# Splitting the cross-attention input preparation (loads, mask shift, key-side operand split) out of stage B into its own stage M of the software pipeline

A Trainium2 kernel in raw Bass, reviewed for correctness before it was run.

## The reference

~~~python
import numpy as np
import jax
import jax.numpy as jnp
def _softmax(x, axis=-1):
    return jax.nn.softmax(x, axis=axis)
def _gelu(x):
    return jax.nn.gelu(x, approximate=True)
def _silu(x):
    return jax.nn.silu(x)
def _sigmoid(x):
    return jax.nn.sigmoid(x)
def _layernorm(x, axis=-1, eps=1e-05):
    m = jnp.mean(x, axis=axis, keepdims=True)
    v = jnp.var(x, axis=axis, keepdims=True)
    return (x - m) / jnp.sqrt(v + eps)
def _scatter_add(tgt, idx, src, axis=0):
    return tgt.at[idx].add(src)
def _segment_sum(src, seg, n):
    return jax.ops.segment_sum(src, seg, n)
kernel_name = 'mk_decoder_preln_d1_seqx_r8_92eac3'
def setup_inputs(seed: int=0):
    np.random.seed(seed)
    _w = jnp.asarray
    def _rec_inputs():
        import jax
        import jax.numpy as jnp
        _rk = jax.random.key(seed)
        x = 7.22e-05 + 1 * jax.random.normal(jax.random.fold_in(_rk, 1), (16, 256, 128), jnp.float32)
        _lenS = 256 - jax.random.randint(jax.random.fold_in(_rk, 7), (16,), 0, max(1, 256 // 4) + 1, jnp.int32)
        _lenS2 = 64 - jax.random.randint(jax.random.fold_in(_rk, 8), (16,), 0, max(1, 64 // 4) + 1, jnp.int32)
        _ctx_1024P = jax.random.normal(jax.random.fold_in(_rk, 11), (16, 16, 128), jnp.float32)
        _ctx_1024c = jax.random.dirichlet(jax.random.fold_in(_rk, 511), 0.3 * jnp.ones((16,), jnp.float32), (16, 64))
        _ctx_1024t = jnp.einsum('bsk,bkd->bsd', _ctx_1024c, _ctx_1024P)
        _ctx_1024t = _ctx_1024t * jax.lax.rsqrt(jnp.mean(jnp.square(_ctx_1024t)) + 1e-12) * 0.953939
        ctx_1024 = 4.13588e-05 + 0.999923 * (_ctx_1024t + 0.3 * jax.random.normal(jax.random.fold_in(_rk, 611), (16, 64, 128), jnp.float32))
        _validS = jnp.arange(256)[None, :] < _lenS[:, None]
        _validS2 = jnp.arange(64)[None, :] < _lenS2[:, None]
        _causal = jnp.tril(jnp.ones((256, 256), dtype=bool))
        mask_BxSxS2_ik1 = jnp.where(jnp.broadcast_to(_validS2[:, None, :], (16, 256, 64)), 1, 0).astype(jnp.int32)
        return (x, ctx_1024, mask_BxSxS2_ik1)
    x, ctx_1024, mask_BxSxS2_ik1 = _rec_inputs()
    def _L0_attn_setup():
        import jax, jax.numpy as jnp
        import numpy as np
        B, S, D_MODEL, H = (4, 256, 128, 16)
        D_K = D_MODEL // H
        key = jax.random.key(seed)
        kx, kq, kk, kv, ko = jax.random.split(key, 5)
        scale = 1.0 / np.sqrt(D_MODEL)
        return {'x': jax.random.normal(kx, (B, S, D_MODEL), dtype=jnp.float32), 'W_q': jax.random.normal(kq, (D_MODEL, D_MODEL), dtype=jnp.float32) * scale, 'W_k': jax.random.normal(kk, (D_MODEL, D_MODEL), dtype=jnp.float32) * scale, 'W_v': jax.random.normal(kv, (D_MODEL, D_MODEL), dtype=jnp.float32) * scale, 'W_out': jax.random.normal(ko, (D_MODEL, D_MODEL), dtype=jnp.float32) * scale}
    _L0_attn_all = _L0_attn_setup()
    _L0_attn_in = {k: v for k, v in _L0_attn_all.items() if k in ('W_q', 'W_k', 'W_v', 'W_out')}
    del _L0_attn_all
    def _L0_xattn_setup():
        import jax, jax.numpy as jnp
        import numpy as np
        B, T, D = (4, 256, 128)
        H, DK, DV = (16, 64, 64)
        key = jax.random.key(seed)
        ks = jax.random.split(key, 12)
        s = 0.02
        return {'query': jax.random.normal(ks[0], (B, T, D), jnp.float32), 'key': jax.random.normal(ks[1], (B, T, D), jnp.float32), 'value': jax.random.normal(ks[2], (B, T, D), jnp.float32), 'mask': jax.random.randint(ks[3], (B, T, T), 0, 2, jnp.int32), 'Wq': jax.random.normal(ks[4], (H * DK, D), jnp.float32) * s, 'bq': jnp.zeros((H * DK,), jnp.float32), 'Wk': jax.random.normal(ks[5], (H * DK, D), jnp.float32) * s, 'bk': jnp.zeros((H * DK,), jnp.float32), 'Wv': jax.random.normal(ks[6], (H * DV, D), jnp.float32) * s, 'bv': jnp.zeros((H * DV,), jnp.float32), 'Wo': jax.random.normal(ks[7], (D, H * DV), jnp.float32) * s, 'bo': jnp.zeros((D,), jnp.float32)}
    _L0_xattn_all = _L0_xattn_setup()
    _L0_xattn_in = {k: v for k, v in _L0_xattn_all.items() if k in ('Wq', 'bq', 'Wk', 'bk', 'Wv', 'bv', 'Wo', 'bo')}
    del _L0_xattn_all
    def _L0_ffn_setup():
        import jax, jax.numpy as jnp
        import numpy as np
        B, S, H = (4, 256, 128)
        D_FF = 4 * H
        NUM_EXPERTS = 8
        TOP_K = 2
        key = jax.random.key(seed)
        ks = jax.random.split(key, 6)
        scale = 0.02
        return {'hidden_states': jax.random.normal(ks[0], (B, S, H), dtype=jnp.float32), 'w_router': jax.random.normal(ks[1], (NUM_EXPERTS, H), dtype=jnp.float32) * scale, 'w1': jax.random.normal(ks[2], (NUM_EXPERTS, D_FF, H), dtype=jnp.float32) * scale, 'b1': jnp.zeros((NUM_EXPERTS, D_FF), dtype=jnp.float32), 'w2': jax.random.normal(ks[3], (NUM_EXPERTS, H, D_FF), dtype=jnp.float32) * scale, 'b2': jnp.zeros((NUM_EXPERTS, H), dtype=jnp.float32)}
    _L0_ffn_all = _L0_ffn_setup()
    _L0_ffn_in = {k: v for k, v in _L0_ffn_all.items() if k in ('w_router', 'w1', 'b1', 'w2', 'b2')}
    del _L0_ffn_all
    return {'x': x, 'ctx_1024': ctx_1024, 'mask_BxSxS2_ik1': mask_BxSxS2_ik1, 'L0_attn_W_q': _L0_attn_in['W_q'], 'L0_attn_W_k': _L0_attn_in['W_k'], 'L0_attn_W_v': _L0_attn_in['W_v'], 'L0_attn_W_out': _L0_attn_in['W_out'], 'L0_xattn_Wq': _L0_xattn_in['Wq'], 'L0_xattn_bq': _L0_xattn_in['bq'], 'L0_xattn_Wk': _L0_xattn_in['Wk'], 'L0_xattn_bk': _L0_xattn_in['bk'], 'L0_xattn_Wv': _L0_xattn_in['Wv'], 'L0_xattn_bv': _L0_xattn_in['bv'], 'L0_xattn_Wo': _L0_xattn_in['Wo'], 'L0_xattn_bo': _L0_xattn_in['bo'], 'L0_ffn_w_router': _L0_ffn_in['w_router'], 'L0_ffn_w1': _L0_ffn_in['w1'], 'L0_ffn_b1': _L0_ffn_in['b1'], 'L0_ffn_w2': _L0_ffn_in['w2'], 'L0_ffn_b2': _L0_ffn_in['b2']}
def reference(x, ctx_1024, mask_BxSxS2_ik1, L0_attn_W_q, L0_attn_W_k, L0_attn_W_v, L0_attn_W_out, L0_xattn_Wq, L0_xattn_bq, L0_xattn_Wk, L0_xattn_bk, L0_xattn_Wv, L0_xattn_bv, L0_xattn_Wo, L0_xattn_bo, L0_ffn_w_router, L0_ffn_w1, L0_ffn_b1, L0_ffn_w2, L0_ffn_b2):
    import jax
    import jax.numpy as jnp
    def _L0_attn_ref(x, W_q, W_k, W_v, W_out):
        import jax, jax.numpy as jnp
        import numpy as np
        B, S, D_MODEL, H = (4, 256, 128, 16)
        D_K = D_MODEL // H
        Bx, Sx, D = x.shape
        q = (x @ W_q.T).reshape(Bx, Sx, H, D_K).transpose(0, 2, 1, 3)
        k = (x @ W_k.T).reshape(Bx, Sx, H, D_K).transpose(0, 2, 1, 3)
        v = (x @ W_v.T).reshape(Bx, Sx, H, D_K).transpose(0, 2, 1, 3)
        scores = jnp.einsum('bhsd,bhtd->bhst', q, k) / jnp.sqrt(jnp.float32(D_K))
        attn = jax.nn.softmax(scores, axis=-1)
        out = jnp.einsum('bhst,bhtd->bhsd', attn, v)
        out = out.transpose(0, 2, 1, 3).reshape(Bx, Sx, D)
        return out @ W_out.T
    def _L0_xattn_ref(query, key, value, mask, Wq, bq, Wk, bk, Wv, bv, Wo, bo):
        import jax, jax.numpy as jnp
        import numpy as np
        B, T, D = (4, 256, 128)
        H, DK, DV = (16, 64, 64)
        b = query.shape[0]
        q = (query @ Wq.T + bq).reshape(b, -1, H, DK).transpose(0, 2, 1, 3)
        k = (key @ Wk.T + bk).reshape(b, -1, H, DK).transpose(0, 2, 1, 3)
        v = (value @ Wv.T + bv).reshape(b, -1, H, DV).transpose(0, 2, 1, 3)
        scores = jnp.einsum('bhqd,bhkd->bhqk', q, k) / jnp.sqrt(jnp.float32(DK))
        m = mask[:, None, :, :] == 0
        scores = jnp.where(m, jnp.float32(-1e+20), scores)
        attn = jax.nn.softmax(scores, axis=-1)
        attn = jnp.where(m, 0.0, attn)
        x = jnp.einsum('bhqk,bhkd->bhqd', attn, v)
        x = x.transpose(0, 2, 1, 3).reshape(b, -1, H * DV)
        return x @ Wo.T + bo
    def _L0_ffn_ref(hidden_states, w_router, w1, b1, w2, b2):
        import jax, jax.numpy as jnp
        import numpy as np
        B, S, H = (4, 256, 128)
        D_FF = 4 * H
        NUM_EXPERTS = 8
        TOP_K = 2
        Bc, Sc, Hc = hidden_states.shape
        E = w_router.shape[0]
        dtype = hidden_states.dtype
        router_logits = jnp.einsum('bsh,eh->bse', hidden_states, w_router)
        topk_values, topk_indices = jax.lax.top_k(router_logits, TOP_K)
        topk_weights = jax.nn.softmax(topk_values.astype(jnp.float32), axis=-1).astype(dtype)
        combine = jnp.sum(jax.nn.one_hot(topk_indices, E, dtype=dtype) * topk_weights[..., None], axis=-2)
        flat = hidden_states.reshape(-1, Hc)
        cw = combine.reshape(-1, E)
        mixed = jnp.zeros_like(flat)
        for e in range(E):
            h1 = jax.nn.gelu(flat @ w1[e].T + b1[e], approximate=False)
            mixed = mixed + cw[:, e:e + 1] * (h1 @ w2[e].T + b2[e])
        return mixed.reshape(Bc, Sc, Hc)
    x = x + _L0_attn_ref(_layernorm(x, axis=-1), L0_attn_W_q, L0_attn_W_k, L0_attn_W_v, L0_attn_W_out)
    x = x + _L0_xattn_ref(_layernorm(x, axis=-1), ctx_1024, ctx_1024, mask_BxSxS2_ik1, L0_xattn_Wq, L0_xattn_bq, L0_xattn_Wk, L0_xattn_bk, L0_xattn_Wv, L0_xattn_bv, L0_xattn_Wo, L0_xattn_bo)
    x = x + _L0_ffn_ref(_layernorm(x, axis=-1), L0_ffn_w_router, L0_ffn_w1, L0_ffn_b1, L0_ffn_w2, L0_ffn_b2)
    return x
_drawn_inputs = setup_inputs
def setup_inputs(seed=0):
    import zlib
    import numpy as np
    out = dict(_drawn_inputs(seed))
    spreads = {'L0_xattn_bq': (0.0, 0.8),
     'L0_xattn_bk': (0.0, 0.8),
     'L0_xattn_bv': (0.0, 0.1),
     'L0_xattn_bo': (0.0, 0.1),
     'L0_ffn_b1': (0.0, 0.474),
     'L0_ffn_b2': (0.0, 0.1)}
    factors = {'L0_xattn_Wq': 8.0, 'L0_xattn_Wk': 8.0}
    for name, (base, spread) in spreads.items():
        noise = np.random.default_rng([zlib.crc32(name.encode()), seed]).standard_normal(out[name].shape)
        drawn = base * np.exp(spread * noise) if base else spread * noise
        out[name] = jnp.asarray(drawn.astype(out[name].dtype))
    for name, factor in factors.items():
        out[name] = (out[name] * factor).astype(out[name].dtype)
    return out
~~~

## The kernel before

This version passed the check below.

Parts that the change does not touch are left out, as marked.

~~~python
from contextlib import ExitStack
import concourse.bass as bass
import concourse.mybir as mybir
import numpy as np
F32, F32R, BF16 = mybir.dt.float32, mybir.dt.float32r, mybir.dt.bfloat16
I32, U32 = mybir.dt.int32, mybir.dt.uint32
ALU, ACT, AX = mybir.AluOpType, mybir.ActivationFunctionType, mybir.AxisListType
P = 128
NB, S, D = 16, 256, 128
ST = S // P
NH, DK = 16, 8
T2, DX = 64, 64
NX = 16
NPAIR = NX // 2
NE, FF = 8, 512
FB = FF // P
NPIECE = 3
ROWS = NPIECE * NPIECE * DK
EPS = 1e-5
MASKED = -1e20
SCALE_A, SCALE_B = DK ** -0.5, DX ** -0.5
END = "end"
NBUF = 2
SUMS = 2
ORDER = [[x.split(":") for x in part.split()] for part in (
    "W:load0 L:load W:load1 W:const W:wqk L:norm W:ctx W:fold0 L:turn W:fold1 L:qk W:vectors L:parts "
    "W:rows W:fold_v0 W:fold_v1 W:bias W:key00 W:key01 W:key02 W:key03 W:value0 W:value1 W:value2 "
    "W:value3 W:store0 L:end | "
    "A:stacks W:key10 W:key11 L:load W:key12 A:v W:key13 L:norm W:value4 A:max0 W:value5 W:value6 L:turn "
    "W:value7 A:max1 W:store1 L:qk W:key20 L:parts W:key21 W:key22 A:max2 W:key23 A:max3 W:value8 A:max4 "
    "W:value9 A:max5 W:value10 A:max6 W:value11 W:store2 A:max7 W:key30 A:turn_max W:key31 A:key0 "
    "W:key32 A:key1 W:key33 W:value12 A:values0 W:value13 A:key2 W:value14 A:values1 W:value15 A:key3 "
    "W:store3 A:values2 A:key4 A:values3 A:key5 A:values4 A:key6 A:values5 A:key7 A:values6 A:values7 "
    "L:end A:end | "
    "W:experts A:stacks B:load L:load B:sums B:shift B:a A:v W:w1_0 B:normalise L:norm A:max0 L:turn B:turn W:w1_1 "
    "A:max1 L:qk L:parts B:project A:max2 W:w1_2 B:turn_x2 B:scores0 A:max3 B:scores1 A:max4 W:w1_3 "
    "A:max5 A:max6 A:max7 A:turn_max B:exp0 W:w1_b B:exp1 A:key0 A:key1 A:values0 B:turn_p00 W:w1_4 "
    "B:turn_p01 A:key2 A:values1 B:turn_p10 B:turn_p11 W:w1_5 A:key3 A:values2 A:key4 A:values3 "
    "B:times_u W:w1_6 B:norm3 A:key5 A:values4 A:key6 A:values5 W:w1_7 A:key7 A:values6 B:turn_x3 "
    "A:values7 L:end A:end B:end W:end | "
    "A:stacks B:load L:load B:sums B:shift B:a C:up0 A:v B:normalise C:route C:up1 L:norm A:max0 L:turn B:turn "
    "C:down0 A:max1 L:qk L:parts C:up2 B:project C:down1 A:max2 C:up3 B:turn_x2 C:down2 B:scores0 C:up4 "
    "C:down3 C:turn_cw A:max3 B:scores1 C:up5 A:max4 C:down4 C:bias2 A:max5 C:up6 A:max6 C:down5 A:max7 "
    "A:turn_max C:up7 C:down6 B:exp0 B:exp1 C:down7 C:end A:key0 A:key1 A:values0 B:turn_p00 B:turn_p01 "
    "A:key2 A:values1 B:turn_p10 B:turn_p11 A:key3 A:values2 A:key4 A:values3 B:times_u B:norm3 A:key5 "
    "A:values4 A:key6 A:values5 A:key7 A:values6 B:turn_x3 A:values7 L:end A:end B:end |"
    "B:load B:sums B:shift B:a C:up0 B:normalise C:route C:up1 B:turn C:down0 C:up2 B:project C:down1 "
    "C:up3 B:turn_x2 C:down2 B:scores0 C:up4 C:down3 C:turn_cw B:scores1 C:up5 C:down4 C:bias2 C:up6 "
    "C:down5 C:up7 C:down6 B:exp0 B:exp1 C:down7 C:end B:turn_p00 B:turn_p01 B:turn_p10 B:turn_p11 "
    "B:times_u B:norm3 B:turn_x3 B:end").split("|")]
class Done:
    def __init__(self, sem, lead, count):
        self.sem, self.lead, self.count = sem, lead, count
class Plan:
    LEAD = {"L": 3, "A": 2, "B": 1, "C": 0, "W": None}
    def __init__(self):
        self.per_batch, self.points, self.once_counts = {}, {}, {}
        self.start()
    def start(self):
        self.counts, self.queues = {}, {}
        return self.queues
    def name(self, point, done):
        self.points[point] = done
        return done
    def before(self, point):
        d = self.points.get(point)
        return d and Done(d.sem, d.lead - 1, d.count)
    def once(self, point):
        return self.points[point]
    def finish(self):
        for sem, n in self.counts.items():
            assert self.per_batch.setdefault(sem, n) == n, sem
    def step(self, engine, stage, make, after=(), sem=None, add=1, apart=False):
        sem = sem or f"{engine}_{stage}"
        counts = self.once_counts if stage == "W" else self.counts
        counts[sem] = counts.get(sem, 0) + add
        after = [d for a in after for d in (a if isinstance(a, list) else [a])]
        self.queues.setdefault(engine, []).append((after, make, sem, add, self.LEAD[stage], apart))
        return Done(sem, self.LEAD[stage], counts[sem])
    def dma(self, engine, stage, name, make, after=()):
        return self.step(engine, stage, make, after, f"dma_{name}", 16)
    def emit(self, eng, queue, sems, j, looped, spare=None):
        passed = {}
        for after, make, sem, add, lead, apart in queue:
            waits = 0
            for d in after:
                if d is None:
                    continue
                if d.lead is None:
                    if not looped and passed.get((d.sem, None), 0) < d.count:
                        passed[d.sem, None] = d.count
                        eng.wait_ge(sems[d.sem], d.count)
                    continue
# ... lines 94 to 103 left out
            if apart and looped and waits:
                eng.memset(spare, 0.0)
            make(eng, None if lead is None else j + lead).then_inc(sems[sem], add)
class Regions:
    def __init__(self, space):
        self.space, self.order = space, list(range(len(space)))
        self.last = [[] for _ in space]
    def start(self):
        self.order.sort()
        self.last = [[d if d.lead is None else Done(d.sem, d.lead - 1, d.count) for d in last] for last in self.last]
def layer_norm(plan, stage, x, out, stats, moments, rstd, half, after, free):
    def statistics(v, b):
        for n in range(ST):
            last = v.bn_stats(stats[:, n, :], x[:, n, :])
        return last
    def aggregate(v, b):
        for n in range(ST):
            last = v.bn_aggr(moments[:, n, :], stats[:, n, :])
        return last
    def normalise(v, b):
        for n in range(ST):
            last = v.tensor_scalar(out[:, n, :], x[:, n, :], moments[:, n, 0:1], rstd[:, n:n + 1],
                                   ALU.subtract, ALU.mult)
        return last
    t = plan.step("vector", stage, statistics, after)
    t = plan.step("vector", stage, aggregate, [t], apart=True)
    t = plan.step("vector", stage, lambda v, b: v.tensor_scalar(
        rstd[:, :], moments[:, :, 1], EPS, None, ALU.add), [t])
    t = plan.step("gpsimd", stage, lambda g, b: g.tensor_tensor(
        rstd[:, :], rstd[:, :], half[:, :], ALU.pow), [t, plan.once("minus half")])
    return plan.step("vector", stage, normalise, [t, *free])
def transpose_tiles(plan, stage, dst, src, ident, after):
    def make(pe, b):
        for n in range(ST):
            last = pe.transpose(dst[:, n * P:(n + 1) * P], src[:, n, :], ident[:, :])
# ... lines 139 to 146 left out
def build(nc, x, ctx_t, mask, attn_w, xq, xk, xv, xo, xbias, bo, w_router, w1, b1, w2, b2, out):
    stack = ExitStack()
    with stack:
        def sb(name, shape, dt=F32, at=stack):
            return at.enter_context(nc.sbuf_tensor(name, shape, dt))
        def psum(name, shape):
            return stack.enter_context(nc.psum_tensor(name, shape, F32))
        def dram(name, shape, dt):
            return nc.dram_tensor(name, shape, dt, kind="Internal").ap()
# ... lines 156 to 178 left out
def made_once(plan, sb, take, free_up, ones, twos, buffers, g):
# ... lines 180 to 197 left out
    r_f = w1_raw[0:NX, 0:2, :].rearrange("h a n -> h (a n)")
    def load(name, dst, src, after=()):
        return plan.name(name, plan.dma("sync", "W", name, lambda e, b: e.dma_start(dst, src), after))
    W = lambda engine, make, after=(): plan.step(engine, "W", make, after)
# ... lines 202 to 232 left out
    yield "ctx"
    def fold(q0, left, right, hi, lo, after):
        n, ps, free = take(twos)
        def make(pe, b):
            for k in range(4):
                for par in range(2):
# ... lines 239 to 319 left out
    GB = 4
    stored = [None] * len(buffers)
    fill = 0
    for g0 in range(0, NB, GB):
        k0 = fill % len(buffers)
        fill += 1
        buf, wait = buffers[k0], stored[k0]
        for h0 in range(0, NX, 4):
            n, ps, free = take(twos)
# ... lines 329 to 359 left out
        fill += 1
        buf, wait = buffers[k0], stored[k0]
        for k in range(GB):
            b0, par = g0 + k // 2 * 2, k % 2
# ... lines 364 to 372 left out
            t = W("vector", lambda v, b, k=k, par=par, buf=buf, ps=ps: v.tensor_tensor(
                buf[:, k, :], ps[:, :], u_bias[:, par, :], ALU.add), [t, *got_ub, wait])
            free_up(twos, n, t)
            if par:
# ... lines 377 to 395 left out
def main(nc, sb, big, small, g):
# ... lines 397 to 410 left out
    NPROB = 3
# ... lines 412 to 443 left out
    def sb_once(name, shape, dt=F32):
        if name not in made:
            made[name] = sb(name, shape, dt)
        return made[name]
    def take(regions, n=None):
        if n is None:
            n = regions.order[0]
# ... lines 451 to 455 left out
    def iteration(has, order, once=None):
# ... lines 457 to 459 left out
        last_of = {}
        def earlier(point, stage):
            assert point in last_of or stage not in has, point
            return last_of.get(point)
# ... lines 464 to 467 left out
        def stage_l():
            L = lambda engine, make, after=(): plan.step(engine, "L", make, after)
# ... lines 470 to 484 left out
            n, ps_qk, free = take_small()
            def project(pe, b):
                for c in range(2):
                    last = three_passes(pe, ps_qk[:, c * S:(c + 1) * S], g["wqk_hi"][:, c, :], g["wqk_lo"][:, c, :],
# ... lines 489 to 507 left out
        def stage_a():
            A = lambda engine, make, after=(): plan.step(engine, "A", make, after)
# ... lines 510 to 528 left out
            t_v = A("scalar", lambda a, b: a.activation(
                v_cols[:, :, :, 0:DK], ps_v[:, 0:ST * P].rearrange("p (m h d) -> p m h d", m=ST, h=NH),
                ACT.Copy), [t, prev("tensor")])
            free_small(n, t_v)
            yield "v"
            for m in range(ST):
                for h0 in range(0, NH, 4):
                    n, ps, free = take(twos)
                    def scores(pe, b, m=m, h0=h0, ps=ps):
                        for h in range(h0, h0 + 4):
                            last = pe.matmul(ps[:, (h - h0) * S:(h - h0 + 1) * S],
                                             q_stack[0:ROWS, h, m * P:(m + 1) * P], k_stack[0:ROWS, h, :],
                                             start=True, stop=True)
                        return last
                    t = A("tensor", scores, [t_st, free])
                    t_mx = A("vector", lambda v, b, m=m, h0=h0, ps=ps: v.tensor_reduce(
                        max_a[:, m, h0:h0 + 4], ps[:, :].rearrange("p (h t) -> p h t", h=4),
                        AX.X, ALU.max), [t])
                    free_up(twos, n, t_mx)
                    yield f"max{m * 4 + h0 // 4}"
            n, ps_m, free = take_small()
            def turn_max(pe, b):
                for m in range(ST):
                    last = pe.transpose(ps_m[0:NH, m * P:(m + 1) * P], max_a[:, m, :], ident[:, :])
                return last
            t = A("tensor", turn_max, [t_mx, free])
            t = A("vector", lambda v, b: v.tensor_scalar(
                max_parts[:, 0, :], ps_m[0:NH, 0:S], -1.0, None, ALU.mult), [t])
            t = A("vector", lambda v, b: v.scalar_tensor_tensor(
                max_rest[:, :], ps_m[0:NH, 0:S], -1.0, max_parts[:, 0, :], ALU.mult, ALU.subtract), [t])
            free_small(n, t)
            t = A("vector", lambda v, b: v.tensor_copy(max_parts[:, 1, :], max_rest[:, :]), [t])
            t = A("vector", lambda v, b: v.tensor_tensor(
                max_parts[:, 2, :], max_rest[:, :], max_parts[:, 1, :], ALU.subtract), [t])
            for k in range(NPIECE):
                t_m = plan.dma("sync", "A", "max_rows", lambda e, b, k=k: e.dma_start(
                    q_stack[ROWS + k:ROWS + k + 1, :, :], max_parts[:, k, :]), [t])
            yield "turn_max"
            t_exp, t_s = [None] * 8, [None] * 8
            t_pv = [None] * 8
            def by_key(u):
                h0, m = 4 * (u // ST), u % ST
                n, ps, free = take(twos)
                def make(pe, b):
                    for h in range(h0, h0 + 4):
                        last = pe.matmul(ps[:, (h - h0) * S:(h - h0 + 1) * S],
                                         k_stack[0:ROWS + NPIECE, h, m * P:(m + 1) * P],
                                         q_stack[0:ROWS + NPIECE, h, :], start=True, stop=True)
                    return last
                t_s[u] = A("tensor", make, [t_m, free])
                t_exp[u] = A("scalar", lambda a, b: a.activation(
                    probs[u % NPROB][:, :, :].rearrange("p h s -> p (h s)"), ps[:, :], ACT.Exp, scale=SCALE_A),
                    [t_s[u], t_pv[u - NPROB] if u >= NPROB else None])
                free_up(twos, n, t_exp[u])
            def times_v(u, sums, free):
                h0, m = 4 * (u // ST), u % ST
                def make(pe, b):
                    for h in range(h0, h0 + 4):
                        j = h - h0
                        last = pe.matmul(sums[32 * j:32 * j + 32, (h0 // 4) * S:(h0 // 4 + 1) * S],
                                         v_cols[:, m, h, :], probs[u % NPROB][:, j, :],
                                         start=(m == 0), stop=(m == ST - 1))
                    return last
                t_pv[u] = A("tensor", make, [t_exp[u], t_v, free])
            by_key(0)
            yield "key0"
            by_key(1)
            yield "key1"
            n, sums, free = take(twos, SUMS)
            for u in range(8):
                times_v(u, sums, free)
                yield f"values{u}"
                if u + 2 < 8:
                    by_key(u + 2)
                    yield f"key{u + 2}"
        def stage_b():
            B = lambda engine, make, after=(): plan.step(engine, "B", make, after)
            prev = lambda engine: Done(f"{engine}_B", 0, END)
            stored = [plan.once(f"{x} stored{k}") for x in "au" for k in range(4)]
            got_a = plan.dma("sync", "B", "a_in", lambda e, b: e.dma_start(a_b, g["a_all"][b]),
                             [plan.before("a parts"), *stored])
            got_r = plan.dma("sync", "B", "r_in", lambda e, b: e.dma_start(
                r_b[:, :, :].rearrange("p h t -> p (h t)"), g["r_all"][b].partition_broadcast(P)),
                [plan.before("shift"), plan.once("r stored")])
            got_mask = plan.dma("sync", "B", "mask_in", lambda e, b: e.dma_start(
                mask_i[:, :, :], g["mask"][b].rearrange("(n p) t -> p n t", p=P)), [plan.before("mask")])
            got_u = plan.dma("sync", "B", "u_in", lambda e, b: e.dma_start(
                u_b[:, :, :], g["u_all"][b].rearrange("p (q d) -> p q d", d=D)), [plan.before("times u"), *stored])
            got_x = plan.dma("sync", "B", "x_keep", lambda e, b: e.dma_start(
                x_keep[:, :, :], g["x"][b].rearrange("(n p) d -> p n d", p=P)), [plan.before("x2")])
            yield "load"
            t = B("scalar", lambda a, b: a.activation(
                o_cols[:, :, :].rearrange("p q s -> p (q s)"), big[SUMS][:, :], ACT.Copy), [Done("tensor_A", 1, END)])
            t_o = t
            free_up(twos, SUMS, t)
            yield "sums"
            t_mk = B("vector", lambda v, b: v.tensor_scalar(
                mask_neg[:, :, :], mask_i[:, :, :], 0.0, MASKED / SCALE_B, ALU.is_equal, ALU.mult), [got_mask])
            plan.name("mask", t_mk)
            t = B("vector", lambda v, b: v.tensor_reduce(any_b[:, :], mask_neg[:, :, :], AX.X, ALU.max), [t_mk])
            t_any = B("vector", lambda v, b: v.tensor_scalar(
                any_b[:, :], any_b[:, :], 0.0, None, ALU.is_equal), [t])
            for m in range(ST):
                t_sh = B("gpsimd", lambda e, b, m=m: e.tensor_tensor(
                    shift[:, m, :, :], r_b[:, :, :], mask_neg[:, m, :].unsqueeze(1).to_broadcast([P, NX, T2]), ALU.add),
                    [t_mk, got_r, plan.before("masked")])
            plan.name("shift", t_sh)
            yield "shift"
            t_ah = B("vector", lambda v, b: v.tensor_copy(a_hi[:, :], a_b), [got_a, plan.before("scores")])
            t_ap = plan.name("a parts", B("gpsimd", lambda e, b: e.tensor_tensor(
                a_lo[:, :], a_b, f32(a_hi[:, :]), ALU.subtract), [t_ah, plan.before("scores")]))
            yield "a"
            for m in range(ST):
                n, ps, free = take_small()
                def turn(pe, b, ps=ps, m=m):
                    for q in range(4):
                        last = pe.transpose(ps[:, q * P:(q + 1) * P], o_cols[:, q, m * P:(m + 1) * P], ident[:, :])
                    return last
                t1 = B("tensor", turn, [t_o, free])
                cols = ps[:, :].rearrange("p (h w) -> p h w", w=32)
                t2 = B("vector", lambda v, b, m=m, cols=cols: v.reciprocal(rec_a[:, m, :], cols[:, :, DK]), [t1])
                t_at = B("vector", lambda v, b, m=m, cols=cols: v.tensor_tensor(
                    attn[:, m, :, :], cols[:, :, 0:DK], rec_a[:, m, :].unsqueeze(2).to_broadcast([P, NH, DK]),
                    ALU.mult), [t2])
                free_small(n, t_at)
            yield "normalise"
            n, ps1, free = take_small()
            t = transpose_tiles(plan, "B", ps1, attn[:, :, :, :].rearrange("p m h d -> p m (h d)"), ident,
                                [t_at, free])
            t = B("scalar", lambda a, b: a.activation(attn_t[:, :], ps1[:, 0:S], ACT.Copy), [t])
            free_small(n, t)
            yield "turn"
            n, ps2, free = take_small()
            def project(pe, b):
                for m in range(ST):
                    last = pe.matmul(ps2[:, m * P:(m + 1) * P], attn_t[:, m * P:(m + 1) * P], g["wv_wo"][:, 1, :],
                                     start=True, stop=True)
                return last
            t = B("tensor", project, [t, free])
            t = B("vector", lambda v, b: v.tensor_tensor(
                x2[:, :, :], ps2[:, 0:S].rearrange("p (m d) -> p m d", m=ST), x_keep[:, :, :], ALU.add),
                [t, got_x])
            plan.name("x2", t)
            free_small(n, t)
            t_bo = B("gpsimd", lambda e, b: e.tensor_tensor(
                x2_bo[:, :, :], x2[:, :, :], g["bo_all"][:, :].unsqueeze(1).to_broadcast([P, ST, D]), ALU.add), [t, plan.once("bo_in")])
            t_n = layer_norm(plan, "B", x2, xn2, stats_b, moments_b, rstd_b, minus_half, [t], [])
            yield "project"
            n, ps3, free = take_small()
            t = transpose_tiles(plan, "B", ps3, xn2, ident, [t_n, free])
            t = B("vector", lambda v, b: v.tensor_copy(x2t_hi[:, :], ps3[:, 0:S]), [t])
            t_xt = B("vector", lambda v, b: v.tensor_tensor(
                x2t_lo[:, :], ps3[:, 0:S], f32(x2t_hi[:, :]), ALU.subtract), [t])
            free_small(n, t_xt)
            yield "turn_x2"
            t_sub = [None] * ST
            for m in range(ST):
                n, ps, free = take(twos)
                def scores(pe, b, m=m, ps=ps):
                    for k in range(2):
                        cols = slice(k * 512, (k + 1) * 512)
                        last = three_passes(pe, ps[:, cols], x2t_hi[:, m * P:(m + 1) * P],
                                            x2t_lo[:, m * P:(m + 1) * P], a_hi[:, cols], a_lo[:, cols])
                    return last
                t = B("tensor", scores, [t_xt, t_ap, free])
                plan.name("scores", t)
                t = B("vector", lambda v, b, m=m, ps=ps: v.tensor_tensor(
                    s_b[:, m, :, :], ps[:, :].rearrange("p (h t) -> p h t", h=NX),
                    shift[:, m, :, :], ALU.add), [t, t_sh])
                plan.name("masked", t)
                free_up(twos, n, t)
                t = B("vector", lambda v, b, m=m: v.tensor_reduce(
                    max_b[:, m, :], s_b[:, m, :, :], AX.X, ALU.max), [t])
                t_sub[m] = B("gpsimd", lambda e, b, m=m: e.tensor_tensor(
                    s_b[:, m, :, :], s_b[:, m, :, :], max_b[:, m, :].unsqueeze(2).to_broadcast([P, NX, T2]),
                    ALU.subtract), [t])
                yield f"scores{m}"
            t_p = [None] * ST
            for m in range(ST):
                t = B("scalar", lambda a, b, m=m: a.activation(
                    s_b[:, m, :, :], s_b[:, m, :, :], ACT.Exp, scale=SCALE_B), [t_sub[m]])
                t = B("vector", lambda v, b, m=m: v.tensor_reduce(
                    rec_b[:, m, :], s_b[:, m, :, :], AX.X, ALU.add), [t])
                t = B("vector", lambda v, b, m=m: v.reciprocal(rec_b[:, m, :], rec_b[:, m, :]), [t])
                t = B("vector", lambda v, b, m=m: v.tensor_scalar(
                    rec_b[:, m, :], rec_b[:, m, :], any_b[:, m:m + 1], None, ALU.mult), [t, t_any])
                t_p[m] = B("vector", lambda v, b, m=m: v.tensor_tensor(
                    s_b[:, m, :, :], s_b[:, m, :, :], rec_b[:, m, :].unsqueeze(2).to_broadcast([P, NX, T2]),
                    ALU.mult), [t])
                yield f"exp{m}"
            t_pt = []
            for m in range(ST):
                for q0 in range(0, NPAIR, 4):
                    n, ps, free = take_small()
                    def turn(pe, b, ps=ps, m=m, q0=q0):
                        for q in range(4):
                            last = pe.transpose(
                                ps[:, q * P:(q + 1) * P],
                                s_b[:, m, 2 * (q0 + q):2 * (q0 + q) + 2, :].rearrange("p h t -> p (h t)"), ident[:, :])
                        return last
                    t = B("tensor", turn, [t_p[m], free])
                    to = p_t[:, q0:q0 + 4, m * P:(m + 1) * P]
                    src = ps[:, :].rearrange("p (q s) -> p q s", q=4)
                    t = B("vector", lambda v, b, to=to, src=src: v.tensor_copy(to, src), [t])
# ... lines 733 to 736 left out
            def times_u(pe, b):
# ... lines 738 to 741 left out
                return last
            t = B("tensor", times_u, [*t_pt, got_u, free])
            yield "times_u"
            plan.name("times u", t)
            t_x3 = B("vector", lambda v, b: v.tensor_tensor(
                x3[:, :, :], ps4[:, 0:S].rearrange("p (m d) -> p m d", m=ST), x2_bo[:, :, :], ALU.add),
                [t, t_bo, earlier("x3 read", "C")])
            plan.name("x3", t_x3)
            free_small(n, t_x3)
# ... lines 751 to 753 left out
            t = transpose_tiles(plan, "B", ps5, xn3, ident, [t_n, free])
            t_xt = plan.name("x3t", B("scalar", lambda a, b: a.activation(x3t[:, :], ps5[:, 0:S], ACT.Copy),
                                      [t, earlier("routed", "C")]))
            free_small(n, t_xt)
            t = B("vector", lambda v, b: v.tensor_copy(x3_hi[:, :], x3t[:, :]), [t_xt, earlier("up", "C")])
            plan.name("x3 parts", B("vector", lambda v, b: v.tensor_tensor(
                x3_lo[:, :], x3t[:, :], f32(x3_hi[:, :]), ALU.subtract), [t, earlier("stored", "C")]))
            yield "turn_x3"
        def stage_c():
            C = lambda engine, make, after=(): plan.step(engine, "C", make, after)
            parts_3, got_x3t, got_x3 = plan.before("x3 parts"), plan.before("x3t"), plan.before("x3")
            t_up, t_gelu, t_down = {}, {}, {}
            def up(e0):
                n, ps, free = take(twos)
                def make(pe, b):
                    for f in range(FB):
                        cols = slice(f * P, (f + 1) * P)
                        last = three_passes(pe, ps[:, f * S:(f + 1) * S], g["w1_hi"][:, e0, cols],
                                            g["w1_lo"][:, e0, cols], x3_hi[:, :], x3_lo[:, :])
                    return last
                t_up[e0] = C("tensor", make, [parts_3, free])
                if e0 == NE - 1:
                    last_of["up"] = t_up[e0]
                def gelu(a, b):
                    for f in range(FB):
# ... lines 779 to 783 left out
            up(0)
            yield "up0"
            n, ps6, free = take_small()
            def route(pe, b):
                for m in range(ST):
                    last = pe.matmul(ps6[:, m * NE:(m + 1) * NE], x3t[:, m * P:(m + 1) * P], g["wr"][:, :],
# ... lines 790 to 799 left out
            def places(v, b):
                for m in range(ST):
                    last = v.max_index(top_i[:, m, :], top_v[:, m, :], logits[:, m, :])
                return last
            t = plan.step("vector", "C", largest, [t], apart=True)
            t_i = plan.step("vector", "C", places, [t], apart=True)
            t = C("vector", lambda v, b: v.tensor_tensor(
                gate[:, 0, :], top_v[:, :, 1], top_v[:, :, 0], ALU.subtract), [t])
            t_e = C("gpsimd", lambda e, b: e.tensor_tensor(
                gate[:, 1, :], g["euler"][:, :], gate[:, 0, :], ALU.pow), [t])
            t_if = C("vector", lambda v, b: v.tensor_copy(top_if[:, :, :], top_i[:, :, 0:2]), [t_i])
            t = C("vector", lambda v, b: v.tensor_scalar(gate[:, 2, :], gate[:, 1, :], 1.0, None, ALU.add), [t_e])
            t = C("vector", lambda v, b: v.reciprocal(gate[:, 2, :], gate[:, 2, :]), [t])
            t = C("vector", lambda v, b: v.tensor_tensor(
                gate[:, 3, :], gate[:, 1, :], gate[:, 2, :], ALU.mult), [t])
            def weigh(v, b):
                for k in range(2):
                    for m in range(ST):
                        last = v.tensor_scalar(cw2[:, k, m, :], g["iota8"][:, :], top_if[:, m, k:k + 1],
                                               gate[:, 2 + k, m:m + 1], ALU.is_equal, ALU.mult)
                return last
            t = C("vector", weigh, [t, t_if])
            t_cw = C("vector", lambda v, b: v.tensor_tensor(
                cw[:, :, :], cw2[:, 0, :, :], cw2[:, 1, :, :], ALU.add), [t])
            yield "route"
            t_mix = [t_cw] * ST
            def down(e0):
                n, ps, free = take_small()
                def make(pe, b):
                    for m in range(ST):
                        for f in range(FB):
                            last = pe.matmul(ps[:, m * P:(m + 1) * P], hidden[e0 % 2][:, f, m * P:(m + 1) * P],
                                             g["w2_sb"][:, e0, f, :], start=(f == 0), stop=(f == FB - 1))
                    return last
                t_down[e0] = C("tensor", make, [t_gelu[e0], free])
                so_far = x3 if e0 == 0 else acc
                for m in range(ST):
                    t_mix[m] = C("vector", lambda v, b, m=m: v.scalar_tensor_tensor(
                        acc[:, m, :], ps[:, m * P:(m + 1) * P], cw[:, m, e0:e0 + 1], so_far[:, m, :],
                        ALU.mult, ALU.add), [t_down[e0], t_mix[m], got_x3])
                if e0 == 0:
                    last_of["x3 read"] = t_mix[ST - 1]
                free_small(n, t_mix[ST - 1])
            for e0 in range(NE):
# ... lines 844 to 848 left out
                if e0 == 3:
                    n, ps7, free = take_small()
                    def turn_cw(pe, b):
                        for m in range(ST):
                            last = pe.transpose(ps7[0:NE, m * P:(m + 1) * P], cw[:, m, :], ident[:, :])
                        return last
                    t = C("tensor", turn_cw, [t_cw, free])
                    t_cwt = C("vector", lambda v, b: v.tensor_copy(cw_t[:, :], ps7[0:NE, 0:S]), [t])
                    free_small(n, t_cwt)
                    yield "turn_cw"
                if e0 == 4:
                    n, ps8, free = take_small()
                    def bias2(pe, b):
                        for m in range(ST):
                            last = pe.matmul(ps8[:, m * P:(m + 1) * P], cw_t[:, m * P:(m + 1) * P],
                                             g["b2_sb"][:, :], start=True, stop=True)
                        return last
                    t = C("tensor", bias2, [t_cwt, free])
                    t_mix = [C("vector", lambda v, b: v.tensor_tensor(
                        acc[:, :, :], ps8[:, 0:S].rearrange("p (m d) -> p m d", m=ST), acc[:, :, :], ALU.add),
                        [t, *t_mix])] * ST
                    free_small(n, t_mix[0])
                    yield "bias2"
            last_of["stored"] = plan.dma("gpsimd", "C", "out", lambda e, b: e.dma_start(
                g["out"][b].rearrange("(n p) d -> p n d", p=P), acc[:, :, :]), t_mix)
        running = {"W": once, "L": stage_l(), "A": stage_a(), "B": stage_b(), "C": stage_c()}
        for stage, until in order:
            if stage in has or (stage == "W" and once):
                for label in running[stage]:
                    if label == until:
                        break
        for stage in has:
            assert next(running[stage], None) is None, stage
        queues = plan.queues
        plan.finish()
        return queues
    def segments_of():
        once = made_once(plan, sb_once, take, free_up, ones, twos, buffers, g)
        first = [(n - 3, iteration(has, ORDER[n], once)) for n, has in enumerate(("L", "LA", "LAB"))]
        assert next(once, None) is None
        before_loop = [regions.last for regions in (ones, twos)]
        iteration("LABC", ORDER[3])
        for regions, last in zip((ones, twos), before_loop):
            regions.last = [a + b for a, b in zip(regions.last, last)]
        return first + [("loop", iteration("LABC", ORDER[3]))] + [
            (NB - len(has), iteration(has, ORDER[n])) for n, has in ((3, "ABC"), (4, "BC"), (4, "C"))]
    segments = segments_of()
    plan.per_batch.update(plan.once_counts)
    sems = {n: nc.alloc_semaphore(n) for n in plan.per_batch}
    ready = nc.alloc_semaphore("constants")
    with nc.Block() as block:
        def run(name):
            def body(eng):
                if name == "vector":
                    eng.memset(k_stack[64:96, :, :], 1.0).then_inc(ready, 1)
                    eng.memset(v_cols[:, :, :, :], 0.0).then_inc(ready, 1)
                    eng.wait_ge(ready, 2)
                    eng.memset(v_cols[:, :, :, DK:DK + 1], 1.0).then_inc(ready, 1)
                eng.wait_ge(ready, 3)
                for j, queues in segments:
                    queue = queues.get(name, [])
                    if not queue:
                        continue
                    if j == "loop":
                        for sem, n in plan.once_counts.items():
                            eng.wait_ge(sems[sem], n)
                        with eng.Fori(0, NB - 3) as reg:
                            plan.emit(eng, queue, sems, reg, True, g["spare"][:, :])
                    else:
                        plan.emit(eng, queue, sems, j, False)
                if name == "gpsimd":
                    eng.wait_ge(sems["dma_out"], NB * plan.per_batch["dma_out"])
            return body
        block.sync(run("sync"))
        block.gpsimd(run("gpsimd"))
        block.vector(run("vector"))
        block.scalar(run("scalar"))
        block.tensor(run("tensor"))
def kernel(x, ctx_1024, mask_BxSxS2_ik1, L0_attn_W_q, L0_attn_W_k, L0_attn_W_v, L0_attn_W_out, L0_xattn_Wq,
           L0_xattn_bq, L0_xattn_Wk, L0_xattn_bk, L0_xattn_Wv, L0_xattn_bv, L0_xattn_Wo, L0_xattn_bo,
# ... lines 929 to 931 left out
    A = np.asarray
    by_pair = lambda w: A(w).reshape(NPAIR, P, D).transpose(1, 0, 2)
    turned = lambda w: A(w).reshape(NH, DK, D).transpose(2, 1, 0).reshape(D, P)
    arrays = {
        "x": A(x),
        "ctx_t": A(ctx_1024).reshape(NB * T2, D).T,
        "mask": A(mask_BxSxS2_ik1),
        "attn_w": np.stack([turned(L0_attn_W_q), turned(L0_attn_W_k), A(L0_attn_W_v).T, A(L0_attn_W_out).T], 1),
        "xq": by_pair(L0_xattn_Wq),
# ... lines 941 to 953 left out
    aps = {n: nc.dram_tensor(n, a.shape, mybir.dt.from_np(a.dtype), kind="ExternalInput").ap()
           for n, a in arrays.items()}
    out = nc.dram_tensor("out", (NB, S, D), F32, kind="ExternalOutput").ap()
# ... lines 957 to 960 left out
~~~

## The change

The change lifts a part of stage B that depends only on the context and the mask into a new stage M. That part is the loads of `a_b`, `r_b` and `mask_i`, the `mask_neg`/`any_b`/`shift` computation, and the `a_hi`/`a_lo` split. M has its own semaphores and generator and keeps B's lead of 1. Stage B picks up M's results through `earlier("a parts", "M")`, `earlier("shift", "M")` and `earlier("any", "M")`. The schedule strings, the `has` strings and the tail segments are extended to match, so that M can later be placed independently of B.

~~~diff
--- before.py
+++ after.py
@@ -31,29 +31,29 @@
     "W:value9 A:max5 W:value10 A:max6 W:value11 W:store2 A:max7 W:key30 A:turn_max W:key31 A:key0 "
     "W:key32 A:key1 W:key33 W:value12 A:values0 W:value13 A:key2 W:value14 A:values1 W:value15 A:key3 "
     "W:store3 A:values2 A:key4 A:values3 A:key5 A:values4 A:key6 A:values5 A:key7 A:values6 A:values7 "
     "L:end A:end | "
-    "W:experts A:stacks B:load L:load B:sums B:shift B:a A:v W:w1_0 B:normalise L:norm A:max0 L:turn B:turn W:w1_1 "
+    "W:experts A:stacks M:load B:load L:load B:sums M:shift M:a A:v W:w1_0 B:normalise L:norm A:max0 L:turn B:turn W:w1_1 "
     "A:max1 L:qk L:parts B:project A:max2 W:w1_2 B:turn_x2 B:scores0 A:max3 B:scores1 A:max4 W:w1_3 "
     "A:max5 A:max6 A:max7 A:turn_max B:exp0 W:w1_b B:exp1 A:key0 A:key1 A:values0 B:turn_p00 W:w1_4 "
     "B:turn_p01 A:key2 A:values1 B:turn_p10 B:turn_p11 W:w1_5 A:key3 A:values2 A:key4 A:values3 "
     "B:times_u W:w1_6 B:norm3 A:key5 A:values4 A:key6 A:values5 W:w1_7 A:key7 A:values6 B:turn_x3 "
     "A:values7 L:end A:end B:end W:end | "
-    "A:stacks B:load L:load B:sums B:shift B:a C:up0 A:v B:normalise C:route C:up1 L:norm A:max0 L:turn B:turn "
+    "A:stacks M:load B:load L:load B:sums M:shift M:a C:up0 A:v B:normalise C:route C:up1 L:norm A:max0 L:turn B:turn "
     "C:down0 A:max1 L:qk L:parts C:up2 B:project C:down1 A:max2 C:up3 B:turn_x2 C:down2 B:scores0 C:up4 "
     "C:down3 C:turn_cw A:max3 B:scores1 C:up5 A:max4 C:down4 C:bias2 A:max5 C:up6 A:max6 C:down5 A:max7 "
     "A:turn_max C:up7 C:down6 B:exp0 B:exp1 C:down7 C:end A:key0 A:key1 A:values0 B:turn_p00 B:turn_p01 "
     "A:key2 A:values1 B:turn_p10 B:turn_p11 A:key3 A:values2 A:key4 A:values3 B:times_u B:norm3 A:key5 "
     "A:values4 A:key6 A:values5 A:key7 A:values6 B:turn_x3 A:values7 L:end A:end B:end |"
-    "B:load B:sums B:shift B:a C:up0 B:normalise C:route C:up1 B:turn C:down0 C:up2 B:project C:down1 "
+    "M:load B:load B:sums M:shift M:a C:up0 B:normalise C:route C:up1 B:turn C:down0 C:up2 B:project C:down1 "
     "C:up3 B:turn_x2 C:down2 B:scores0 C:up4 C:down3 C:turn_cw B:scores1 C:up5 C:down4 C:bias2 C:up6 "
     "C:down5 C:up7 C:down6 B:exp0 B:exp1 C:down7 C:end B:turn_p00 B:turn_p01 B:turn_p10 B:turn_p11 "
     "B:times_u B:norm3 B:turn_x3 B:end").split("|")]
 class Done:
     def __init__(self, sem, lead, count):
         self.sem, self.lead, self.count = sem, lead, count
 class Plan:
-    LEAD = {"L": 3, "A": 2, "B": 1, "C": 0, "W": None}
+    LEAD = {"L": 3, "A": 2, "M": 1, "B": 1, "C": 0, "W": None}
     def __init__(self):
         self.per_batch, self.points, self.once_counts = {}, {}, {}
         self.start()
     def start(self):
@@ -600,19 +600,39 @@
                 yield f"values{u}"
                 if u + 2 < 8:
                     by_key(u + 2)
                     yield f"key{u + 2}"
+        def stage_m():
+            M = lambda engine, make, after=(): plan.step(engine, "M", make, after)
+            stored = [plan.once(f"{x} stored{k}") for x in "au" for k in range(4)]
+            got_a = plan.dma("sync", "M", "a_in", lambda e, b: e.dma_start(a_b, g["a_all"][b]),
+                             [plan.before("a parts"), *stored])
+            got_r = plan.dma("sync", "M", "r_in", lambda e, b: e.dma_start(
+                r_b[:, :, :].rearrange("p h t -> p (h t)"), g["r_all"][b].partition_broadcast(P)),
+                [plan.before("shift"), plan.once("r stored")])
+            got_mask = plan.dma("sync", "M", "mask_in", lambda e, b: e.dma_start(
+                mask_i[:, :, :], g["mask"][b].rearrange("(n p) t -> p n t", p=P)), [plan.before("mask")])
+            yield "load"
+            t_mk = M("vector", lambda v, b: v.tensor_scalar(
+                mask_neg[:, :, :], mask_i[:, :, :], 0.0, MASKED / SCALE_B, ALU.is_equal, ALU.mult), [got_mask])
+            plan.name("mask", t_mk)
+            t = M("vector", lambda v, b: v.tensor_reduce(any_b[:, :], mask_neg[:, :, :], AX.X, ALU.max), [t_mk])
+            last_of["any"] = M("vector", lambda v, b: v.tensor_scalar(
+                any_b[:, :], any_b[:, :], 0.0, None, ALU.is_equal), [t])
+            for m in range(ST):
+                t_sh = M("gpsimd", lambda e, b, m=m: e.tensor_tensor(
+                    shift[:, m, :, :], r_b[:, :, :], mask_neg[:, m, :].unsqueeze(1).to_broadcast([P, NX, T2]), ALU.add),
+                    [t_mk, got_r, plan.before("masked")])
+            last_of["shift"] = plan.name("shift", t_sh)
+            yield "shift"
+            t_ah = M("vector", lambda v, b: v.tensor_copy(a_hi[:, :], a_b), [got_a, plan.before("scores")])
+            last_of["a parts"] = plan.name("a parts", M("gpsimd", lambda e, b: e.tensor_tensor(
+                a_lo[:, :], a_b, f32(a_hi[:, :]), ALU.subtract), [t_ah, plan.before("scores")]))
+            yield "a"
         def stage_b():
             B = lambda engine, make, after=(): plan.step(engine, "B", make, after)
             prev = lambda engine: Done(f"{engine}_B", 0, END)
             stored = [plan.once(f"{x} stored{k}") for x in "au" for k in range(4)]
-            got_a = plan.dma("sync", "B", "a_in", lambda e, b: e.dma_start(a_b, g["a_all"][b]),
-                             [plan.before("a parts"), *stored])
-            got_r = plan.dma("sync", "B", "r_in", lambda e, b: e.dma_start(
-                r_b[:, :, :].rearrange("p h t -> p (h t)"), g["r_all"][b].partition_broadcast(P)),
-                [plan.before("shift"), plan.once("r stored")])
-            got_mask = plan.dma("sync", "B", "mask_in", lambda e, b: e.dma_start(
-                mask_i[:, :, :], g["mask"][b].rearrange("(n p) t -> p n t", p=P)), [plan.before("mask")])
             got_u = plan.dma("sync", "B", "u_in", lambda e, b: e.dma_start(
                 u_b[:, :, :], g["u_all"][b].rearrange("p (q d) -> p q d", d=D)), [plan.before("times u"), *stored])
             got_x = plan.dma("sync", "B", "x_keep", lambda e, b: e.dma_start(
                 x_keep[:, :, :], g["x"][b].rearrange("(n p) d -> p n d", p=P)), [plan.before("x2")])
@@ -621,24 +641,8 @@
                 o_cols[:, :, :].rearrange("p q s -> p (q s)"), big[SUMS][:, :], ACT.Copy), [Done("tensor_A", 1, END)])
             t_o = t
             free_up(twos, SUMS, t)
             yield "sums"
-            t_mk = B("vector", lambda v, b: v.tensor_scalar(
-                mask_neg[:, :, :], mask_i[:, :, :], 0.0, MASKED / SCALE_B, ALU.is_equal, ALU.mult), [got_mask])
-            plan.name("mask", t_mk)
-            t = B("vector", lambda v, b: v.tensor_reduce(any_b[:, :], mask_neg[:, :, :], AX.X, ALU.max), [t_mk])
-            t_any = B("vector", lambda v, b: v.tensor_scalar(
-                any_b[:, :], any_b[:, :], 0.0, None, ALU.is_equal), [t])
-            for m in range(ST):
-                t_sh = B("gpsimd", lambda e, b, m=m: e.tensor_tensor(
-                    shift[:, m, :, :], r_b[:, :, :], mask_neg[:, m, :].unsqueeze(1).to_broadcast([P, NX, T2]), ALU.add),
-                    [t_mk, got_r, plan.before("masked")])
-            plan.name("shift", t_sh)
-            yield "shift"
-            t_ah = B("vector", lambda v, b: v.tensor_copy(a_hi[:, :], a_b), [got_a, plan.before("scores")])
-            t_ap = plan.name("a parts", B("gpsimd", lambda e, b: e.tensor_tensor(
-                a_lo[:, :], a_b, f32(a_hi[:, :]), ALU.subtract), [t_ah, plan.before("scores")]))
-            yield "a"
             for m in range(ST):
                 n, ps, free = take_small()
                 def turn(pe, b, ps=ps, m=m):
                     for q in range(4):
@@ -689,13 +693,13 @@
                         cols = slice(k * 512, (k + 1) * 512)
                         last = three_passes(pe, ps[:, cols], x2t_hi[:, m * P:(m + 1) * P],
                                             x2t_lo[:, m * P:(m + 1) * P], a_hi[:, cols], a_lo[:, cols])
                     return last
-                t = B("tensor", scores, [t_xt, t_ap, free])
+                t = B("tensor", scores, [t_xt, earlier("a parts", "M"), free])
                 plan.name("scores", t)
                 t = B("vector", lambda v, b, m=m, ps=ps: v.tensor_tensor(
                     s_b[:, m, :, :], ps[:, :].rearrange("p (h t) -> p h t", h=NX),
-                    shift[:, m, :, :], ALU.add), [t, t_sh])
+                    shift[:, m, :, :], ALU.add), [t, earlier("shift", "M")])
                 plan.name("masked", t)
                 free_up(twos, n, t)
                 t = B("vector", lambda v, b, m=m: v.tensor_reduce(
                     max_b[:, m, :], s_b[:, m, :, :], AX.X, ALU.max), [t])
@@ -710,9 +714,9 @@
                 t = B("vector", lambda v, b, m=m: v.tensor_reduce(
                     rec_b[:, m, :], s_b[:, m, :, :], AX.X, ALU.add), [t])
                 t = B("vector", lambda v, b, m=m: v.reciprocal(rec_b[:, m, :], rec_b[:, m, :]), [t])
                 t = B("vector", lambda v, b, m=m: v.tensor_scalar(
-                    rec_b[:, m, :], rec_b[:, m, :], any_b[:, m:m + 1], None, ALU.mult), [t, t_any])
+                    rec_b[:, m, :], rec_b[:, m, :], any_b[:, m:m + 1], None, ALU.mult), [t, earlier("any", "M")])
                 t_p[m] = B("vector", lambda v, b, m=m: v.tensor_tensor(
                     s_b[:, m, :, :], s_b[:, m, :, :], rec_b[:, m, :].unsqueeze(2).to_broadcast([P, NX, T2]),
                     ALU.mult), [t])
                 yield f"exp{m}"
@@ -870,9 +874,9 @@
                     free_small(n, t_mix[0])
                     yield "bias2"
             last_of["stored"] = plan.dma("gpsimd", "C", "out", lambda e, b: e.dma_start(
                 g["out"][b].rearrange("(n p) d -> p n d", p=P), acc[:, :, :]), t_mix)
-        running = {"W": once, "L": stage_l(), "A": stage_a(), "B": stage_b(), "C": stage_c()}
+        running = {"W": once, "L": stage_l(), "A": stage_a(), "M": stage_m(), "B": stage_b(), "C": stage_c()}
         for stage, until in order:
             if stage in has or (stage == "W" and once):
                 for label in running[stage]:
                     if label == until:
@@ -883,16 +887,16 @@
         plan.finish()
         return queues
     def segments_of():
         once = made_once(plan, sb_once, take, free_up, ones, twos, buffers, g)
-        first = [(n - 3, iteration(has, ORDER[n], once)) for n, has in enumerate(("L", "LA", "LAB"))]
+        first = [(n - 3, iteration(has, ORDER[n], once)) for n, has in enumerate(("L", "LA", "LAMB"))]
         assert next(once, None) is None
         before_loop = [regions.last for regions in (ones, twos)]
-        iteration("LABC", ORDER[3])
+        iteration("LAMBC", ORDER[3])
         for regions, last in zip((ones, twos), before_loop):
             regions.last = [a + b for a, b in zip(regions.last, last)]
-        return first + [("loop", iteration("LABC", ORDER[3]))] + [
-            (NB - len(has), iteration(has, ORDER[n])) for n, has in ((3, "ABC"), (4, "BC"), (4, "C"))]
+        return first + [("loop", iteration("LAMBC", ORDER[3]))] + [
+            (NB - left, iteration(has, ORDER[n])) for left, has, n in ((3, "AMBC", 3), (2, "MBC", 4), (1, "C", 4))]
     segments = segments_of()
     plan.per_batch.update(plan.once_counts)
     sems = {n: nc.alloc_semaphore(n) for n in plan.per_batch}
     ready = nc.alloc_semaphore("constants")
~~~

## The check

The check is the build for the chip, then a run in the instruction-level simulator with its race detector on. The run must end, and the outputs must be finite and agree with the reference within bounds. The ways it can end:

A. it passes
B. a data race: two accesses to the same memory (SBUF, PSUM or DRAM) that nothing orders, a PSUM bank conflict among them
C. a semaphore race: a wait that different increments can meet, or an increment or clear that is not ordered with a wait and can change what the wait sees
D. deadlock or hang: instructions wait on each other for ever, whether the build finds the cycle, the simulator stops, or the run times out
E. NaN or inf turns up in an output or on the way
F. wrong values: finite, but they differ from the reference by more than the check allows
G. a read of memory that was never written or still holds another tile's data, or an access out of bounds
H. the build refuses the kernel: no space, an operand or instruction that the hardware rules do not allow, or a check of the builder such as low-precision accumulation
I. the chip stops the program with an error

## The review, before the run

**Instruction order.** `B:load` becomes `M:load B:load`, and `B:sums B:shift B:a` becomes `B:sums M:shift M:a`, in ORDER[2], [3] and [4]. Sync still issues a_in, r_in, mask_in, u_in, x_keep. Vector, gpsimd, scalar and tensor keep their old sequences. Only the semaphores counted by the moved compute steps differ, so the question is whether every wait still names the right increment and whether any order relied on the shared counter.

**Trips.** The prologue gives j = -3, -2, -1 with "L", "LA", "LAMB". The loop runs j = 0..12. The tail is `NB - left` = 13, 14, 15 with "AMBC", "MBC", "C". M has lead 1, so it covers batches 0..15 exactly as B does. `NB - len(has)` would have gone wrong with the extra letter, and it was replaced. ORDER indices 3, 4, 4 are unchanged.

**Generator end.** There is no `M:end`, but nothing follows `yield "a"`. So `assert next(running[stage], None) is None` holds and no step is dropped.

**Counts.** Each batch gives vector_M 4 increments (mask_neg, reduce, is_equal, a_hi) and gpsimd_M 3 (two shifts, a_lo). a_in, r_in and mask_in stay at 16 each. Every iteration with M has the same counts, so `finish` agrees. For batch 5 the `any` wait is vector_M >= 4*5+3 = 23. Only the in-order vector queue can raise it, and the producer comes earlier in that queue. `END` appears only on other stages' semaphores in the visible code. Two more semaphores are small against the 256 on the core, of which some are reserved.

**Buffers, reuse across batches:**
- `mask_i`: the DMA waits `plan.before("mask")`, the vector_M step of the previous batch. Safe.
- `mask_neg`: gpsimd reads it for `shift`. Vector waited for that through `earlier("shift", "M")` at scores before reaching the next batch's write. Vector's own reduce was waited on by the is_equal step. Safe.
- `any_b`: this is the doubtful place, because the write is now counted on vector_M and the read (exp) on vector_B. The Trainium skill's page "VectorE: DVE Perf Modes" says program order alone does not protect a same-engine read after write. The read waits `earlier("any", "M")`. For the overwrite, `t_p[m]` waits on the reading tensor_scalar, so vector has seen both reads finish before the next batch. Safe.
- `shift`: gpsimd waits `plan.before("masked")`, the m=1 add of the previous batch. Vector waits for the second shift, whose count includes the first. Safe.
- `r_b`: reloaded after `before("shift")`, past both readers. Safe.
- `a_b`: reloaded after `before("a parts")`. That gpsimd step itself waits `t_ah`, so both readers are done. Safe.
- `a_hi`, `a_lo`: both writers wait `before("scores")`, and tensor waits `earlier("a parts", "M")`, which follows `t_ah`. Safe.
- DRAM `a_all`/`r_all`: the one-time `stored` and `r stored` waits moved with the loads. `u_in` keeps its own list.

**Names.** `last_of` is fresh per iteration. M:a and M:shift come before B:scores0 in every order, so `earlier` finds the points. B occurs in no `has` without M. No visible use of `t_ap`, `t_sh` or `t_any` remains in stage B. On the first pass `before` yields None, as it did earlier.

**Deadlock.** The new waits point at the same producers as before, with the same queue order, so no cycle is added.

**PSUM, dtypes, numerics.** M takes no PSUM region, so the rotation of `ones` and `twos` is unchanged. Operands, shapes and arithmetic were moved verbatim.

**Least trusted.** The omitted middle of `emit` turns (lead, count) into a threshold. If it treated stage letters specially, M could be mishandled. The visible signature uses only `lead` and `sem`, and `LEAD` has the new key. The longer set of loop-dependent wait values is a small build risk.

Chances: A 92%, B 3%, C 1%, D 1%, E 0%, F 1%, G 0%, H 2%, I 0%.

Forecast: A.

## The result

The version passed the check.

## Which parts matter

Each of these was run through the same check:

- the change without its part at lines 35 to 41 (from `"W:experts A:stacks B:load L:load B:sums B:shift B:a A:v W:w1_0 B:norm`) of the kernel before: was refused by the build ("AssertionError: a parts /   line 891, in segments_of: first = [(n - 3, iteration(has, ORDER[n], once)) for n, has in enumerate(("L", "LA", "LAMB"))] /   line 881, in iteration: for label in running[stage]:")

## Why

The change regroups steps without reordering any engine's queue. In ORDER[2], [3] and [4], `M:load B:load` and `B:sums M:shift M:a` emit the moved steps where `B:load` and `B:sums B:shift B:a` emitted them. `LEAD` gives M the same 1 as B. What does change is the counter: the moved compute steps now increment `vector_M` and `gpsimd_M`. The DMA semaphores keep their names, because `plan.dma` builds them from the name alone.

**Hand-over from M to B.** The tensor engine's scores wait `earlier("a parts", "M")`. That is the third gpsimd_M step of the batch, and it follows `t_ah`, so `a_hi` and `a_lo` are both written. Vector's masked add waits `earlier("shift", "M")`, the second of the two shift adds, so its count covers the first.

The `any_b` scaling waits `earlier("any", "M")`, the third of four vector_M increments per batch. For batch 5 that is 4*5+3 = 23, raised by a step already earlier in the same queue. The Trainium skill's page "VectorE: DVE Perf Modes" says queue order alone does not make a same-engine read after write safe, so the read should not rest on it. Here the wait is also implied by a longer chain: the masked add waits for the scores, the scores wait for the `a_lo` step, and that step waits for the fourth vector_M increment.

**Reuse in the next batch:**
- `a_b` is reloaded after `plan.before("a parts")`, a step that itself waited for the vector read.
- `r_b` is reloaded after `plan.before("shift")`.
- `mask_i` is reloaded after `plan.before("mask")`.
- `shift` is rewritten after `plan.before("masked")`. When M:shift is emitted, that name still holds the previous batch's second masked add.
- `a_hi` and `a_lo` are rewritten after `plan.before("scores")`.
- `mask_neg` and `any_b` are rewritten by vector, which has by then waited for both the gpsimd readers and its own.

Each of the three moved loads also waits, through these names, for a step that consumed its predecessor. So two loads never share a DMA semaphore in flight.

**Batches.** M runs at j = -1 in "LAMB", at 0..12 in the loop, and at 13 and 14 in the tail: batches 0..15. The tail now writes its trip as `NB - left`. The old `NB - len(has)` would have given 12 for "AMBC" and 13 for "MBC" (not run).

**The run with a part left out.** With the ORDER[2] and ORDER[3] strings left as they were, the build stopped, at ORDER[2], with `AssertionError: a parts`. The code explains the name. Stage B no longer yields "shift", so `B:shift` drives its generator past normalise, turn, project and turn_x2 to the scores. There `assert point in last_of or stage not in has, point` fails, because M is in "LAMB" and has emitted nothing. A missed schedule entry of this kind is therefore refused, not raced.

**A slip the assertion would not catch.** `earlier` returns None when the stage is absent from `has`. A tail entry of "BC" in place of "MBC" would drop all three waits and all of M's work for batch 15. Stage B would then use batch 14's `shift`, `any_b`, `a_hi` and `a_lo`. `finish` compares only semaphores that were counted, so it would stay silent (not run).

**Not settled.** The middle of `emit`, which turns a lead and a count into a threshold, is not printed. The pass supports it but does not show it. No run removed one of the new `earlier` waits or the tail edit, so what each of them guards rests on reading.

## On a chip

A simulator pass says nothing about time: the skill's SBUF page says a VectorE instruction with two SBUF inputs contends with a GpSimd instruction that reads SBUF, and the one that starts second is blocked, so moving M's gpsimd steps later could cost or gain on a chip. The waits on `a parts` and `shift` cross engines, which queue order does not cover; no chip run of this kernel is shown.

## The review in hindsight

The forecast was right. The deciding step was "Instruction order": it showed that the new schedule strings reproduce the old per-engine queues. That reduced the question to whether each wait still names the right increment.

The "Counts" and "Buffers" steps answered that for the printed code, and the "Names" step added the check that "M:a and M:shift come before B:scores0 in every order" and that B occurs in no `has` without M. The run with the old ORDER[2] and ORDER[3] strings shows that the first half matters in ORDER[2]: there the build stops on the point "a parts". The second half matters as much, because `earlier` would return None without complaint there, though no run tests it.

The trip count caught the `len(has)` trap. The counts of 4 vector and 3 gpsimd increments per batch agree with the code. The doubt left over, the omitted lines of `emit`, was a fair one to leave open.

## What to carry to other kernels

When steps move from one pipeline stage to another, compare the emitted order per engine first, then check each wait that crossed the new boundary against its new counter. Check every schedule and every set of active stages, prologue, loop and tail, because the new stage has to run for each batch that its consumer handles; here the build refused the kernel when one prologue schedule and the loop schedule lacked it, and stopped at the prologue one. Look for lookups that return nothing when a stage is absent: they can drop a wait without a message. Also check arithmetic that uses the length of a stage list, since a new letter shifts it.
